# A change to a kernel

A Trainium2 kernel in raw Bass. Each change is traced through the code before it is run; then its result is given, and at the end why.

## The inputs

The reference program's inputs, by name, type and shape:

~~~text
L0_attn_hidden_states: float32 [4, 1024, 128]
L0_attn_Wq: float32 [128, 128]
L0_attn_bq: float32 [128]
L0_attn_Wk: float32 [8, 128]
L0_attn_Wv: float32 [8, 128]
L0_attn_bv: float32 [8]
L0_attn_Wo: float32 [128, 128]
L0_attn_bo: float32 [128]
L0_ffn_w_gate: int32 [384, 128]
L0_ffn_w_up: int32 [384, 128]
L0_ffn_w_down: int32 [128, 384]
L1_attn_Wq: float32 [128, 128]
L1_attn_bq: float32 [128]
L1_attn_Wk: float32 [128, 128]
L1_attn_bk: float32 [128]
L1_attn_Wv: float32 [128, 128]
L1_attn_bv: float32 [128]
L1_attn_Wo: float32 [128, 128]
L1_attn_bo: float32 [128]
L1_attn_beta: float32 [1]
L1_ffn_w_gate: int32 [384, 128]
L1_ffn_w_up: int32 [384, 128]
L1_ffn_w_down: int32 [128, 384]
~~~

## The kernel

This version passes the check below. Parts that the changes do not touch are left out, as marked.

~~~python
import numpy as np
import concourse.bass as bass
from concourse import mybir
from contextlib import ExitStack
F32 = mybir.dt.float32
BF16 = mybir.dt.bfloat16
I32 = mybir.dt.int32
ACT = mybir.ActivationFunctionType
ALU = mybir.AluOpType
AX = mybir.AxisListType
ds = bass.ds
B, T, D = 4, 1024, 128
P = 128
H0, HD = 16, 8
HID, BLK = 384, 3
NT = B * T // P
TPC = 4
CH = TPC * P
NC = B * T // CH
EPS = 1e-5
W_SCALE = float(np.float32(1.0 / 127.0))
Q_SCALE = HD ** -0.5
HG = 2
HPG = H0 // HG
PAIRS = B * HG
UNITS = 2 * PAIRS
KT = T // P
GROUPS = KT * 2
A_STEPS = TPC * HPG
AHEAD = 12
ROWS = 9 * HD
MROWS = 3
ARENA = 44 * CH
W_Q0, W_O0, W_Q1, W_K1, W_V1, W_O1, W_KV0 = range(7)
W_GATE, W_UP, W_DOWN = (7, 16), (10, 19), (13, 22)
NW = 25
def build(nc, x_in, Wq0, bq0, Wk0, Wv0, bv0, Wo0, bo0, wg0, wu0, wd0,
          Wq1, bq1, Wk1, bk1, Wv1, bv1, Wo1, bo1, beta1, wg1, wu1, wd1, out):
    ctx = ExitStack()
    with ctx:
        def sb(name, shape, dt=F32):
            return ctx.enter_context(nc.sbuf_tensor(name, shape, dt))
        def sem(name):
            return ctx.enter_context(nc.semaphore(name))
        q_scr = nc.dram_tensor("q_scr", [HD, 3, UNITS, HPG, CH], BF16, kind="Internal").ap()
        k_scr = nc.dram_tensor("k_scr", [B, HG, HD, 3, 3 * T], BF16, kind="Internal").ap()
        c_scr = nc.dram_tensor("c_scr", [PAIRS, 2, P, CH], F32, kind="Internal").ap()
        r_scr = nc.dram_tensor("r_scr", [PAIRS, 2, 4, 2, CH], F32, kind="Internal").ap()
        n_scr = nc.dram_tensor("n_scr", [PAIRS, P // HG, T], F32, kind="Internal").ap()
# ... lines 50 to 57 left out
        ones_row = sb("ones_row", [MROWS, T], BF16)
# ... lines 59 to 76 left out
        kb = sb("kb", [P, 2, T], BF16)
# ... lines 78 to 86 left out
        def carve(buffer, at):
            at = [at]
            def part(words):
                at[0] += words
                assert at[0] <= buffer.shape[-1], (at, buffer.shape)
                return buffer[:, at[0] - words:at[0]]
            return part
        part = carve(arena, 0)
        v_all = part(PAIRS * KT * 64).rearrange("p (i k s c) -> p i k s c", i=PAIRS, k=KT, s=2)
        qf = part(NC * CH).rearrange("p (c t) -> p c t", c=NC)
        nat_words = part(NW * D)
        int_words = part(18 * D)
# ... lines 99 to 103 left out
        q_parts = part(3 * CH).bitcast(BF16).rearrange("p (s n t) -> p s n t", s=2, n=3)
        y_sb = part(2 * CH).rearrange("p (s t) -> p s t", s=2)
        hid0 = nat_words[:, 0:2 * BLK * CH].rearrange("p (s n t) -> p s n t", s=2, n=BLK)
        silu0 = int_words[:, 0:2 * CH].rearrange("p (s t) -> p s t", s=2)
        up0 = part(2 * CH).rearrange("p (s t) -> p s t", s=2)
# ... lines 109 to 111 left out
        def two(n=1):
            return part(2 * n * CH).rearrange("p (s n t) -> p s n t", s=2, n=n)[:, :, 0 if n == 1 else slice(0, n), :]
        hid1, silu1, up1 = two(BLK), two(), two()
        (s_q, s_qn, s_k, s_kn, kv, kvn, c_kv, c_kvn, c_k, c_kn, p1, p2, p3, p4, attn) = (
            two() for _ in range(15))
# ... lines 117 to 122 left out
        ps = ctx.enter_context(nc.psum_tensor("ps", [P, 8, CH], F32))
        ident_ready = sem("ident_ready")
        consts_ready = sem("consts_ready")
        x_loaded = [sem(f"x_loaded{n}") for n in range(NC)]
        w_loaded = sem("w_loaded")
        wi_loaded = sem("wi_loaded")
        small_loaded = sem("small_loaded")
        stack_zeros = sem("stack_zeros")
        kb_ones = sem("kb_ones")
        wz_ready = sem("wz_ready")
        w_cast = sem("w_cast")
# ... lines 134 to 176 left out
        gu_done = [sem(f"gu_done{n}") for n in range(2)]
        gu_taken = [sem(f"gu_taken{n}") for n in range(2)]
        h_ready = [sem(f"h_ready{n}") for n in range(2)]
        y_done = [sem(f"y_done{n}") for n in range(2)]
        y_taken = sem("y_taken")
        x_added = [sem(f"x_added{n}") for n in range(2)]
        cn_loaded = sem("cn_loaded")
# ... lines 184 to 201 left out
        def wait(eng, s, count):
            if not isinstance(count, int) or count > 0:
                eng.wait_ge(s, count)
        def address(eng, *aps):
            for ap in aps:
                if not isinstance(ap.offset, int):
                    eng.compute_val(ap.offset * mybir.dt.size(ap.dtype))
        def pairs(eng, body, first, last):
            for i in range(first):
                body(i)
            with eng.Fori(first, PAIRS - last) as i:
                body(i)
            for i in range(PAIRS - last, PAIRS):
                body(i)
        def batches(eng, body):
            body(0)
            with eng.Fori(1, B - 1) as b:
                body(b)
            body(B - 1)
        def is_first(b):
            return isinstance(b, int) and b == 0
        def is_last(b):
            return isinstance(b, int) and b == B - 1
        def is_last_pair(i):
            return isinstance(i, int) and i == PAIRS - 1
        def b_bank(i, g, k):
            if is_last_pair(i) and (g > A_OVER or g == A_OVER and k >= 2):
                return (4, 5, 0, 1)[k]
            return 4 + k % 2
        @block.sync
        def _(sp):
            for c in range(NC):
                sp.dma_start(xres[:, c * TPC:(c + 1) * TPC, :],
                             x_in.rearrange("b t d -> (b t) d")[c * CH:(c + 1) * CH, :]
                             .rearrange("(n p) d -> p n d", p=P)).then_inc(x_loaded[c], 16)
            def store_k(b, g, stored):
                src = k_parts[32 * b:32 * b + HD, :, :].rearrange("p n t -> p (n t)").unsqueeze(1)
                sp.dma_start(k_scr[b, g, :, :, :], src.broadcast_to([HD, 3, 3 * T])).then_inc(stored, 16)
            def store_q(c, g):
                b, tc = divmod(c, 2)
                rows = slice(HPG * HD * g, HPG * HD * (g + 1))
                sp.wait_ge(q_step, 4 * c + 4)
                for m in range(3):
                    dst = q_scr[:, m, 2 * (HG * b + g) + tc, :, :].rearrange("d h t -> h d t")
                    sp.dma_start(dst, q_parts[rows, tc, m, :]).then_inc(q_stored[tc][g], 16)
            def stacks(q_dst, k_dst, i, par):
                q_src = q_rd[:, ds(2 * i + par, 1), :].broadcast_to([3 * HD, 3, HPG * CH])
                k_src = k_rd[ds(i, 1)].squeeze(0)
                address(sp, q_src, k_src)
                return [(q_dst[0:ROWS, par, :, :].rearrange("p h t -> p (h t)"), q_src), (k_dst[0:ROWS, par, :], k_src)]
            def load_a(i, par):
                u = 2 * i + par
                moves = stacks(qa, ka, i, par)
                wait(sp, a_scores, A_STEPS * (u - 1))
                for dst, src in moves:
                    sp.dma_start(dst, src).then_inc(a_in[par], 16)
            def load_b(i, par):
                u = 2 * i + par
                moves = stacks(qb, kb, i, par)
                moves.append((v_st[:, par, :, :, :].rearrange("p k s c -> p (k s c)"),
                              v_all[:, ds(i, 1), :, :, :].rearrange("p i k s c -> p (i k s c)")))
                wait(sp, pv_done, GROUPS * (u - 1))
                for dst, src in moves:
                    sp.dma_start(dst, src).then_inc(b_in[par], 16)
            def load_m(i, par):
                u = 2 * i + par
                sp.wait_ge(nm_step, 4 * u + 4)
                for p in range(MROWS):
                    sp.dma_start(qb[ROWS + p:ROWS + p + 1, par, :, :],
                                 nm_parts[:, par, p, :]).then_inc(m_in[par], 16)
            def store_ctx(i, par):
                dst = c_scr[ds(i, 1), par, :, :].squeeze(0)
                address(sp, dst)
                sp.wait_ge(ctx_taken, 2 * i + par + 1)
                sp.dma_start(dst, ctx_raw[:, par, :]).then_inc(ctx_stored[par], 16)
            def load_sums(p):
                src = c_scr[ds(p, 1), :, :, :]
                src = bass.AP(tensor=c_scr.tensor, offset=src.offset + 16 * CH,
                              ap=[[32 * CH, 8], [64, 16], [1, 64]])
                address(sp, src)
                for n in range(2):
                    sp.wait_ge(ctx_stored[n], 16 * (p + 1))
                sp.dma_start(sums[:, :], src).then_inc(sums_in, 16)
            def store_rsum(p):
                dst = r_scr[ds(p, 1)].squeeze(0).rearrange("u g s (a t) -> (u g s a) t", t=64)
                address(sp, dst)
                sp.wait_ge(rsum_ready, p + 1)
                sp.dma_start(dst, rsum[:, :]).then_inc(rsum_stored, 16)
            def load_ctx(p):
                moves = []
                for par in range(2):
                    for s in range(2):
                        rows = slice(32 * s, 32 * s + 32)
                        moves.append((ctx_in[rows, par, :], c_rd[ds(p, 1), par, :, 8 * s:8 * s + 8, :].squeeze(0)))
                        moves.append((rec_in[rows, par, :], r_scr[ds(p, 1), par, :, s, :].squeeze(0).unsqueeze(1)
                                      .broadcast_to([4, HD, CH])))
                address(sp, *(src for _, src in moves))
                sp.wait_ge(rsum_stored, 16 * (p + 1))
                for dst, src in moves:
                    sp.dma_start(dst, src).then_inc(ctx_loaded, 16)
            def store_ctx_n(p):
                dst = n_scr[ds(p, 1)].squeeze(0)
                address(sp, dst)
                sp.wait_ge(ctx_n_ready, p + 1)
                sp.dma_start(dst, ctx_n.rearrange("p u t -> p (u t)")).then_inc(ctx_n_stored, 16)
            sp.wait_ge(kb_ones, 32)
            sp.wait_ge(k_done, 1)
            store_k(0, 0, k_stored[0])
            store_q(0, 0)
            sp.wait_ge(k_stored[0], 16)
            sp.wait_ge(q_stored[0][0], 48)
            load_a(0, 0)
            store_q(1, 0)
            sp.wait_ge(q_stored[1][0], 48)
            load_a(0, 1)
            sp.wait_ge(v_ones, 3)
            sp.wait_ge(v_all_ready, 8)
            load_b(0, 0)
            for b in range(B):
                for g in range(HG):
                    if b or g:
                        store_k(b, g, k_stored[1])
            for c in range(2):
                store_q(c, 1)
            for c in range(2, NC):
                for g in range(HG):
                    store_q(c, g)
            load_m(0, 0)
            sp.wait_ge(k_stored[1], 16 * (B * HG - 1))
            for tc in range(2):
                for g in range(HG):
                    sp.wait_ge(q_stored[tc][g], 48 * B)
            load_a(1, 0)
            def load_cn(b):
                src = n_scr[ds(2 * b, 2)].rearrange("i r t -> (i r) t")
                if b == 0:
                    sp.wait_ge(a_scores, A_STEPS * UNITS)
                sp.wait_ge(ctx_n_stored, 16 * min(2 * b + 2, PAIRS))
                wait(sp, proj_done, 2 * b)
                sp.dma_start(cn, src).then_inc(cn_loaded, 16)
            def during(i):
                last = isinstance(i, int) and i + 1 >= PAIRS
                last2 = isinstance(i, int) and i + 2 >= PAIRS
                if not is_first(i):
                    store_ctx(i - 1, 1)
                load_b(i, 1)
                if not is_first(i):
                    load_sums(i - 1)
                if not last:
                    load_a(i + 1, 1)
                if not is_first(i):
                    store_rsum(i - 1)
                if last:
                    load_cn(0)
                load_m(i, 1)
                if not is_first(i):
                    load_ctx(i - 1)
                store_ctx(i, 0)
                if not last:
                    load_b(i + 1, 0)
                if not last2:
                    load_a(i + 2, 0)
                if not is_first(i):
                    store_ctx_n(i - 1)
                if not last:
                    load_m(i + 1, 0)
            pairs(sp, during, 1, 2)
            def store(b, tc):
                dst = out[ds(b, 1), tc * CH:(tc + 1) * CH, :].squeeze(0).rearrange("(n p) d -> p n d", p=P)
                address(sp, dst)
                sp.wait_ge(x_added[1], 2 * b + tc + 1)
                sp.dma_start(dst, result[:, tc, :, :]).then_inc(out_stored[tc], 16)
            load_cn(1)
            store_ctx(PAIRS - 1, 1)
            load_sums(PAIRS - 1)
            store_rsum(PAIRS - 1)
            load_ctx(PAIRS - 1)
            store_ctx_n(PAIRS - 1)
            for b in range(2, B + 2):
                if b < B:
                    load_cn(b)
                for tc in range(2):
                    store(b - 2, tc)
            for tc in range(2):
                sp.wait_ge(out_stored[tc], 16 * B)
        def add_y0(pool, c):
            pool.wait_ge(y_taken, c + 1)
            pool.wait_ge(x_biased, c + 1)
            tiles = xres[:, TPC * c:TPC * (c + 1), :]
            nc.gpsimd.tensor_tensor(tiles, tiles, y_sb[:, c % 2, :].rearrange("p (n d) -> p n d", d=D),
                                    ALU.add).then_inc(x_added[0], 1)
        @block.gpsimd
        def _(pool):
            nc.gpsimd.memset(ident[:, :], 0.0).then_inc(ident_ready, 1)
            pool.wait_ge(ident_ready, 1)
            nc.gpsimd.affine_select(out=ident[:, :], in_=ident[:, :], compare_op=ALU.not_equal, fill=1.0,
                                    base=0, pattern=[[-1, P]], channel_multiplier=1).then_inc(ident_ready, 1)
            nc.gpsimd.memset(ones_row[:, :], 1.0).then_inc(consts_ready, 1)
            nc.gpsimd.memset(ones[:, :], 1.0).then_inc(consts_ready, 1)
            pool.wait_ge(wz_ready, 1)
            def col(v):
                return v.rearrange("(d a) -> d a", a=1)
            pool.dma_start(bq0c, col(bq0)).then_inc(small_loaded, 16)
            for b in range(B):
# ... lines 406 to 416 left out
            nc.gpsimd.memset(v_all[:, :, :, :, :], 0.0).then_inc(v_ones, 1)
            for stack in (kb, ka, qa, qb):
                nc.gpsimd.memset(stack[:].bitcast(F32), 0.0).then_inc(stack_zeros, 1)
            pool.wait_ge(v_ones, 1)
            for s in range(2):
                nc.gpsimd.memset(v_all[:, :, :, s, 16 + s:17 + s], 1.0).then_inc(v_ones, 1)
            pool.wait_ge(small_loaded, 16 * 15)
            def bias_x(c):
                pool.wait_ge(xn_ready, TPC * (c + 1))
                tiles = xres[:, TPC * c:TPC * (c + 1), :]
                nc.gpsimd.tensor_tensor(tiles, tiles, bo_b[:, 0, :].unsqueeze(1).broadcast_to([P, TPC, D]),
                                        ALU.add).then_inc(x_biased, 1)
            def hidden(layer, c, tc, act_g, up, hid):
                wait(pool, y_done[layer], c - 1)
                for k in range(BLK):
                    n = BLK * c + k
                    slot = (BLK * tc + k) % 2
                    pool.wait_ge(gu_taken[layer], 2 * n + 2)
                    nc.gpsimd.tensor_tensor(hid[:, tc, k, :], act_g[:, slot, :], up[:, slot, :],
                                            ALU.mult).then_inc(h_ready[layer], 1)
            for c in range(NC):
                hidden(0, c, c % 2, silu0, up0, hid0)
                bias_x(c)
                if c:
                    add_y0(pool, c - 1)
            add_y0(pool, NC - 1)
            def normalise(p):
                pool.wait_ge(ctx_loaded, 128 * (p + 1))
                wait(pool, ctx_n_stored, 16 * p)
                nc.gpsimd.tensor_tensor(ctx_n, ctx_in, rec_in, ALU.mult).then_inc(ctx_n_ready, 1)
# ... lines 447 to 449 left out
            def combine(b, tc):
                c = 2 * b + tc
                n = 6 * c
                pool.wait_ge(scans, 4 * c + 4)
                wait(pool, attn_ready, c - 1)
                for a, (dst, other, runs) in enumerate(((p3, p4, (c_k, c_kn)), (p1, p2, (c_kv, c_kvn)))):
                    for d, q, run in ((dst, s_q, runs[0]), (other, s_qn, runs[1])):
                        nc.gpsimd.tensor_tensor(d[:, tc, :], q[:, tc, :], run[:, tc, :],
                                                ALU.mult).then_inc(pool_step, 1)
                    pool.wait_ge(pool_step, n + 3 * a + 2)
                    nc.gpsimd.tensor_tensor(dst[:, tc, :], dst[:, tc, :], other[:, tc, :],
                                            ALU.add).then_inc(pool_step, 1)
            def mix(b):
                for tc in range(2):
                    hidden(1, 2 * b + tc, tc, silu1, up1, hid1)
                    combine(b, tc)
            batches(pool, mix)
        @block.scalar
        def _(act):
            act.wait_ge(wz_ready, 1)
            for s, w in ((W_Q0, Wq0), (W_O0, Wo0), (W_Q1, Wq1), (W_K1, Wk1), (W_V1, Wv1), (W_O1, Wo1)):
                act.dma_start(w_nat[:, s, :], w).then_inc(w_loaded, 16)
            act.dma_start(w_nat[0:HD, W_KV0, :], Wk0).then_inc(w_loaded, 16)
            act.dma_start(w_nat[HD:2 * HD, W_KV0, :], Wv0).then_inc(w_loaded, 16)
            for n, (g, u, d) in enumerate(((wg0, wu0, wd0), (wg1, wu1, wd1))):
                at = 9 * n
                act.dma_start(w_int[:, at:at + 3, :], g.rearrange("(n p) d -> p n d", p=P)).then_inc(wi_loaded, 16)
                act.dma_start(w_int[:, at + 3:at + 6, :], u.rearrange("(n p) d -> p n d", p=P)).then_inc(wi_loaded, 16)
                act.dma_start(w_int[:, at + 6:at + 9, :], d.rearrange("p (n d) -> p n d", d=D)).then_inc(wi_loaded, 16)
            act.wait_ge(stats_step, 2 * NT + 1)
            nc.scalar.activation(rstd[:, :], vare[:, :], ACT.Sqrt).then_inc(std_ready, 1)
            act.wait_ge(consts_ready, 2)
            act.wait_ge(stack_zeros, 4)
            for par in range(2):
                act.dma_start(kb[ROWS:ROWS + MROWS, par, :], ones_row[:, :]).then_inc(kb_ones, 16)
            for g in range((NW + 3) // 4):
                n = min(4, NW - 4 * g)
                act.wait_ge(w_turned, g + 1)
                nc.scalar.copy(wT[:, 4 * g:4 * g + n, :], ps[:, g % 2, 0:n * D].rearrange("p (n d) -> p n d", d=D)
                               ).then_inc(w_ready, 1)
            def silu_and_up(layer, n, at, banks, act_g, up):
                slot = at % 2
                wait(act, h_ready[layer], n - 1)
                for r in range(2):
                    act.wait_ge(gu_done[layer], 2 * n + r + 1)
                    src = ps[:, banks[(2 * at + r) % 3], :]
                    if r == 0:
                        nc.scalar.activation(act_g[:, slot, :], src, ACT.Silu).then_inc(gu_taken[layer], 1)
                    else:
                        nc.scalar.copy(up[:, slot, :], src).then_inc(gu_taken[layer], 1)
            for c in range(NC):
                act.wait_ge(x_turned, c + 1)
                nc.scalar.copy(xnT[:, c * CH:(c + 1) * CH], ps[:, 2 + c % 2, :]).then_inc(xnT_ready, 1)
                if c % 2 and c // 2 in range(1, 1 + EARLY):
                    silu_and_up(0, c // 2 - 1, c // 2 - 1, GU0_BANKS, silu0, up0)
            act.wait_ge(small_loaded, 16 * 15)
            for h in range(2):
                act.wait_ge(kv_proj, h + 1)
                nc.scalar.activation(kvT[:, h * CH:(h + 1) * CH], ps[:, 6 + h, :], ACT.Identity,
                                     bias=kvbc).then_inc(kvT_ready, 1)
            act.wait_ge(bq_scaled, 1)
            for c in range(NC):
                act.wait_ge(q_proj, c + 1)
                nc.scalar.activation(qf[:, c, :], ps[:, c % 4, :], ACT.Identity, bias=bq0c,
                                     scale=Q_SCALE).then_inc(q_f32, 1)
            def take_y0(c):
                act.wait_ge(y_done[0], c + 1)
                wait(act, x_added[0], c - 1)
                nc.scalar.copy(y_sb[:, c % 2, :], ps[:, 6, :]).then_inc(y_taken, 1)
            for c in range(NC):
                for k in range(EARLY if c == 0 else 0, BLK):
                    silu_and_up(0, BLK * c + k, (BLK * c + k) % (2 * BLK), GU0_BANKS, silu0, up0)
                if c:
                    take_y0(c - 1)
            take_y0(NC - 1)
            nc.scalar.activation(be, be, ACT.Exp).then_inc(be_exp, 1)
            def std1(b):
                act.wait_ge(ln_step, LN_STEPS * b + bt + 1)
                nc.scalar.activation(rstd[:, 0:bt], vare[:, 0:bt], ACT.Sqrt).then_inc(std1_ready, 1)
            def take_xnT1(b):
                for n in range(2):
                    act.wait_ge(x1_turned, 2 * b + n + 1)
                    nc.scalar.copy(xnT[:, n * CH:(n + 1) * CH], ps[:, 3 - n, :]).then_inc(xnT1_ready, 1)
            def take_ctx(i, par):
                u = 2 * i + par
                act.wait_ge(pv_done, GROUPS * (u + 1))
                wait(act, ctx_stored[par], 16 * i)
                nc.scalar.copy(ctx_raw[:, par, :], ps[:, 6 + par, :]).then_inc(ctx_taken, 1)
            def exps(i):
                for g in range(2 * GROUPS):
                    n = 2 * GROUPS * i + g
                    if g == 1 and not (isinstance(i, int) and i == 0):
                        take_ctx(i - 1, 1)
                    if g == GROUPS + 1:
                        take_ctx(i, 0)
                    wait(act, pv_done, n - 1)
                    for k in range(4):
                        act.wait_ge(b_scores, 4 * n + k + 1)
                        nc.scalar.activation(probs[:, g % 2, k, :], ps[:, b_bank(i, g, k), :],
                                             ACT.Exp).then_inc(exp_done, 1)
                    if is_last_pair(i) and g == STD_AT:
                        std1(0)
                    if is_last_pair(i) and g == TURN_AT:
                        take_xnT1(0)
            pairs(act, exps, 1, 1)
            take_ctx(PAIRS - 1, 1)
            def mix(b):
                for tc in range(2):
# ... lines 558 to 568 left out
                    nc.scalar.activation(s_kn[:, tc, :], ps[:, 1, :], ACT.Sigmoid, bias=nk_bias,
                                         scale=nbe).then_inc(sig_ready, 1)
                    if tc == 1 and not is_last(b):
                        std1(b + 1)
                    for k in range(BLK):
                        silu_and_up(1, BLK * c + k, BLK * tc + k, GU1_BANKS, silu1, up1)
                if not is_last(b):
                    take_xnT1(b + 1)
            batches(act, mix)
        @block.vector
        def _(dve):
            nc.vector.memset(w_nat[:, W_KV0, :], 0.0)
            nc.vector.memset(cols[:, :], 0.0).then_inc(wz_ready, 1)
            def invert_std(r, v, t, s, n):
                nc.vector.reciprocal(r, r).then_inc(s, 1)
                dve.wait_ge(s, n + 1)
                nc.vector.tensor_tensor(t, r, r, ALU.mult).then_inc(s, 1)
                dve.wait_ge(s, n + 2)
                nc.vector.scalar_tensor_tensor(out=t, in0=t, scalar=-0.5, in1=v, op0=ALU.mult,
                                               op1=ALU.mult).then_inc(s, 1)
                dve.wait_ge(s, n + 3)
                nc.vector.scalar_tensor_tensor(out=r, in0=t, scalar=1.5, in1=r, op0=ALU.add,
                                               op1=ALU.mult).then_inc(s, 1)
                dve.wait_ge(s, n + 4)
# ... lines 593 to 626 left out
            def split_q(c):
                s = c % 2
                dve.wait_ge(q_f32, c + 1)
                for g in range(HG):
                    wait(dve, q_stored[s][g], 48 * (c // 2))
                nc.vector.tensor_copy(q_parts[:, s, 0, :], qf[:, c, :]).then_inc(q_step, 1)
                dve.wait_ge(q_step, 4 * c + 1)
                nc.vector.tensor_tensor(q_rest[:, s, :], qf[:, c, :], q_parts[:, s, 0, :],
                                        ALU.subtract).then_inc(q_step, 1)
                dve.wait_ge(q_step, 4 * c + 2)
                nc.vector.tensor_copy(q_parts[:, s, 1, :], q_rest[:, s, :]).then_inc(q_step, 1)
                dve.wait_ge(q_step, 4 * c + 3)
                nc.vector.tensor_tensor(q_parts[:, s, 2, :], q_rest[:, s, :], q_parts[:, s, 1, :],
                                        ALU.subtract).then_inc(q_step, 1)
# ... lines 641 to 650 left out
            def max_step(a, pos):
                par, s = divmod(pos, A_STEPS)
                tt, h = divmod(s, HPG)
                dve.wait_ge(a_scores, a + 1)
                slot = 2 * (pos % 2)
                nc.vector.tensor_reduce(negmax[:, par, h, tt:tt + 1], ps[:, slot:slot + 2, :], AX.XY,
                                        ALU.max, negate=True).then_inc(max_taken, 1)
            def split_max(i, par, step):
                u = 2 * i + par
                src = ps[0:32, 6 + par, 0:P]
                parts = nm_parts[:, par, :, :]
                if step == 0:
                    wait(dve, m_in[par], 48 * i)
                    dve.wait_ge(negmax_turned, u + 1)
                    nc.vector.tensor_copy(parts[:, 0, :], src).then_inc(nm_step, 1)
                    return
                dve.wait_ge(nm_step, 4 * u + step)
                if step == 1:
                    nc.vector.tensor_tensor(nm_rest[:, :], src, parts[:, 0, :], ALU.subtract).then_inc(nm_step, 1)
                if step == 2:
                    nc.vector.tensor_copy(parts[:, 1, :], nm_rest[:, :]).then_inc(nm_step, 1)
                if step == 3:
                    nc.vector.tensor_tensor(parts[:, 2, :], nm_rest[:, :], parts[:, 1, :],
                                            ALU.subtract).then_inc(nm_step, 1)
            for a in range(START_A):
                max_step(a, a)
                if 0 <= a - TURN_MAX_FIRST - 1 < 4:
                    split_max(0, 0, a - TURN_MAX_FIRST - 1)
                if a % 4 == 1 and a // 4 + 2 < NC:
                    split_q(a // 4 + 2)
            def invert_sums(p):
                dve.wait_ge(sums_in, 16 * (p + 1))
                wait(dve, rsum_stored, 16 * p)
                nc.vector.reciprocal(rsum[:, :], sums[:, :]).then_inc(rsum_ready, 1)
            def maxima(i):
                for g in range(2 * GROUPS):
                    for r in range(2):
                        x = START_A + 2 * g + r
                        a = 2 * A_STEPS * i + x
                        if not (isinstance(a, int) and a >= UNITS * A_STEPS):
                            max_step(a, x % (2 * A_STEPS))
                        par, step = divmod(2 * (g - TURN_MAX) + r, 2 * GROUPS)
                        if 0 <= step < 4 and not (par and is_last_pair(i)):
                            split_max(i + par, 1 - par, step)
                    if g == 9 and not is_first(i):
                        invert_sums(i - 1)
            pairs(dve, maxima, 1, 1)
# ... lines 698 to 707 left out
            def add_proj(b, n):
                if n == 0:
                    wait(dve, xn1_ready, bt * b)
                    wait(dve, x1_biased, 2 * b)
                dve.wait_ge(proj_done, 2 * b + n + 1)
                nc.vector.tensor_tensor(x1[:, TPC * n:TPC * n + TPC, :], xres[:, ds(bt * b + TPC * n, TPC), :],
                                        ps[:, 3, :].rearrange("p (n d) -> p n d", d=D),
                                        ALU.add).then_inc(proj_added, 1)
# ... lines 716 to 728 left out
            def normalise(b):
                dve.wait_ge(std1_ready, b + 1)
                invert_std(rstd[:, 0:bt], vare[:, 0:bt], tmp32[:, 0:bt], ln_step, LN_STEPS * b + bt + 1)
                wait(dve, x1_turned, 2 * b)
                for t in range(bt):
                    nc.vector.tensor_scalar(xn1[:, t, :], x1[:, t, :], mv1[:, t, 0:1], rstd[:, t:t + 1],
                                            ALU.subtract, ALU.mult).then_inc(xn1_ready, 1)
            def linear_attention(b, tc):
# ... lines 737 to 746 left out
                for dst, k in ((c_kv, kv), (c_kvn, kvn), (c_k, s_k), (c_kn, s_kn)):
                    start = 0.0 if tc == 0 else dst[:, 0, CH - 1:CH]
                    nc.vector.tensor_tensor_scan(dst[:, tc, :], ones[:, :], k[:, tc, :], start,
                                                 ALU.mult, ALU.add).then_inc(scans, 1)
            def divide(b, tc):
                c = 2 * b + tc
                dve.wait_ge(pool_step, 6 * c + 3)
                nc.vector.reciprocal(p4[:, tc, :], p3[:, tc, :]).then_inc(rden_ready, 1)
                dve.wait_ge(pool_step, 6 * c + 6)
                wait(dve, y_done[1], c - 1)
                dve.wait_ge(rden_ready, c + 1)
                nc.vector.tensor_tensor(attn[:, tc, :], p1[:, tc, :], p4[:, tc, :], ALU.mult).then_inc(attn_ready, 1)
            def add_y1(tc, b):
                wait(dve, out_stored[tc], 16 * b)
                dve.wait_ge(x1_biased, 2 * b + 2)
                dve.wait_ge(y_done[1], 2 * b + tc + 1)
                nc.vector.tensor_tensor(result[:, tc, :, :], xres[:, ds(bt * b + TPC * tc, TPC), :],
                                        ps[:, 7, :].rearrange("p (n d) -> p n d", d=D),
                                        ALU.add).then_inc(x_added[1], 1)
# ... lines 766 to 770 left out
            def mix(b):
                if not is_last(b):
                    add_proj(b + 1, 0)
                linear_attention(b, 0)
                if not is_first(b):
                    divide(b - 1, 1)
                    add_y1(0, b - 1)
                if not is_last(b):
                    add_proj(b + 1, 1)
                    statistics(b + 1)
                linear_attention(b, 1)
                if not is_last(b):
                    normalise(b + 1)
                divide(b, 0)
                if not is_first(b):
                    add_y1(1, b - 1)
            batches(dve, mix)
            divide(B - 1, 1)
            for tc in range(2):
                add_y1(tc, B - 1)
        @block.tensor
        def _(pe):
            def turn(dst, src):
                return nc.tensor.transpose(dst, src, ident[:, :])
            pe.wait_ge(ident_ready, 2)
            pe.wait_ge(w_loaded, 16 * 8)
            pe.wait_ge(wz_ready, 1)
            for g in range((NW + 3) // 4):
                if g == 1:
                    pe.wait_ge(w_cast, 1)
                wait(pe, w_ready, g - 1)
                for n in range(4 * g, min(4 * g + 4, NW)):
                    last = turn(ps[:, g % 2, (n % 4) * D:(n % 4 + 1) * D], w_nat[:, n, :])
                last.then_inc(w_turned, 1)
            def gate_or_up(layer, n, at, bank, rhs):
                k, r = at // 2 % BLK, at % 2
                wait(pe, gu_taken[layer], n - 2)
                nc.tensor.matmul(ps[:, bank, :], wT[:, (W_GATE, W_UP)[r][layer] + k, :], rhs,
                                 start=True, stop=True).then_inc(gu_done[layer], 1)
            def swiglu0(n):
                c, r = divmod(n, 2 * BLK + TPC)
                if r < 2 * BLK and c < NC:
                    n = 2 * BLK * c + r
                    if n == 2 * EARLY:
                        pe.wait_ge(v_all_ready, 8)
                    gate_or_up(0, n, n % (4 * BLK), GU0_BANKS[n % 3], xnT[:, c * CH:(c + 1) * CH])
                elif r >= 2 * BLK and c > 0:
                    t = r - 2 * BLK
                    if t == 0:
                        pe.wait_ge(h_ready[0], BLK * c)
                        wait(pe, y_taken, c - 1)
                    for k in range(BLK):
                        last = nc.tensor.matmul(ps[:, 6, t * D:(t + 1) * D], hid0[:, (c - 1) % 2, k, t * P:(t + 1) * P],
                                                wT[:, W_DOWN[0] + k, :], start=(k == 0), stop=(k == BLK - 1))
                    if t == TPC - 1:
                        last.then_inc(y_done[0], 1)
            for c in range(NC):
                pe.wait_ge(xn_ready, TPC * (c + 1))
                wait(pe, xnT_ready, c - 1)
                for n in range(TPC):
                    last = turn(ps[:, 2 + c % 2, n * P:(n + 1) * P], xn[:, TPC * c + n, :])
                last.then_inc(x_turned, 1)
                if 2 <= c < 2 + 2 * EARLY:
                    if c == 2:
                        pe.wait_ge(w_ready, 4)
                        pe.wait_ge(xnT_ready, 1)
                    swiglu0(c - 2)
            pe.wait_ge(w_ready, (NW + 3) // 4)
            pe.wait_ge(xnT_ready, NC)
            pe.wait_ge(gu_taken[0], 2 * EARLY)
            for h in range(2):
                for b in range(B):
                    last = nc.tensor.matmul(ps[32 * b:32 * b + 32, 6 + h, :], wT[:, W_KV0, 0:32],
                                            xnT[:, b * T + h * CH:b * T + (h + 1) * CH], start=True, stop=True)
                last.then_inc(kv_proj, 1)
            for c in range(NC):
                wait(pe, q_f32, c - 3)
                nc.tensor.matmul(ps[:, c % 4, :], wT[:, W_Q0, :], xnT[:, c * CH:(c + 1) * CH],
                                 start=True, stop=True).then_inc(q_proj, 1)
                if c == 3:
                    pe.wait_ge(kvT_ready, 2)
                    for h in range(2):
                        for n in range(4):
                            k = 4 * h + n
                            last = turn(ps[:, 6 + h, n * P:(n + 1) * P], kvT[:, k * P:(k + 1) * P])
                        last.then_inc(v_turned, 1)
            pieces = (NC + 1) * (2 * BLK + TPC)
            def project_ctx(b, n):
                if n == 0:
                    pe.wait_ge(cn_loaded, 16 * (b + 1))
                    wait(pe, xnT1_ready, 2 * b)
                else:
                    pe.wait_ge(proj_added, 2 * b + 1)
                for t in range(TPC):
                    last = nc.tensor.matmul(ps[:, 3, t * D:(t + 1) * D],
                                            cn[:, n * CH + t * P:n * CH + (t + 1) * P], wT[:, W_O0, :],
                                            start=True, stop=True)
                last.then_inc(proj_done, 1)
            def turn_xn1(b, n):
                pe.wait_ge(xn1_ready, bt * b + TPC * (n + 1))
                if n == 0:
                    pe.wait_ge(proj_added, 2 * b + 2)
                else:
                    wait(pe, kv_ready, 4 * b)
                for t in range(TPC):
                    last = turn(ps[:, 3 - n, t * P:(t + 1) * P], xn1[:, n * TPC + t, :])
                last.then_inc(x1_turned, 1)
            def a_step(a, pos, loads):
                par, s = divmod(pos, A_STEPS)
                tt, h = divmod(s, HPG)
                if s == 0:
                    pe.wait_ge(a_in[par], A_LOADS * (loads + 1))
                wait(pe, max_taken, a - 1)
                for half in range(2):
                    last = nc.tensor.matmul(ps[:, 2 * (pos % 2) + half, :], qa[:, par, h, tt * P:(tt + 1) * P],
                                            ka[:, par, half * CH:(half + 1) * CH], start=True, stop=True)
                last.then_inc(a_scores, 1)
            def turn_max(i, par):
                u = 2 * i + par
                pe.wait_ge(max_taken, A_STEPS * (u + 1))
                if is_first(u):
                    pe.wait_ge(y_taken, NC)
                wait(pe, ctx_taken, u - 1)
                turn(ps[0:32, 6 + par, 0:P], negmax[:, par, :, :].rearrange("p h t -> p (h t)")
                     ).then_inc(negmax_turned, 1)
            def b_pair(i, g, k2):
                n = 2 * GROUPS * i + g
                par, u_g = divmod(g, GROUPS)
                kt, slot = divmod(u_g, 2)
                if u_g == 0 and k2 == 0:
                    pe.wait_ge(b_in[par], B_LOADS * (i + 1))
                    pe.wait_ge(m_in[par], 48 * (i + 1))
                for j in range(2):
                    k = 2 * k2 + j
                    if is_last_pair(i) and (g > A_OVER or g == A_OVER and k2 == 1):
                        if g == A_OVER and j == 0:
                            pe.wait_ge(max_taken, A_STEPS * UNITS)
                        else:
                            wait(pe, exp_done, 4 * n + k - 3)
                    else:
                        wait(pe, exp_done, 4 * n + k - 1)
                    nc.tensor.matmul(ps[:, b_bank(i, g, k), :], kb[:, par, kt * P:(kt + 1) * P],
                                     qb[:, par, 4 * slot + 2 * k2 + j, :], start=True, stop=True
                                     ).then_inc(b_scores, 1)
            def pv(i, g):
                n = 2 * GROUPS * i + g
                par, u_g = divmod(g, GROUPS)
                kt, slot = divmod(u_g, 2)
                pe.wait_ge(exp_done, 4 * n + 4)
                if u_g == 0:
                    pe.wait_ge(nm_step, 4 * (2 * i + par) + 4)
                for q in range(4):
                    last = nc.tensor.matmul(ps[32 * q:32 * q + 32, 6 + par, :], v_st[:, par, kt, slot, :],
                                            probs[:, g % 2, q, :], start=(u_g == 0), stop=(u_g == GROUPS - 1))
                last.then_inc(pv_done, 1)
            for n in range(2 * EARLY, PIECES_FIRST):
                swiglu0(n)
            done = PIECES_FIRST
            pe.wait_ge(q_f32, NC)
            for a in range(START_A):
                a_step(a, a, 0)
                upto = PIECES_FIRST + (pieces - PIECES_FIRST) * (a + 1) // PIECES_STEPS
                for n in range(done, min(upto, pieces)):
                    swiglu0(n)
                done = max(done, upto)
                if a == TURN_MAX_FIRST:
                    turn_max(0, 0)
            pe.wait_ge(kb_ones, 32)
            pe.wait_ge(gu_taken[0], 2 * BLK * NC)
            def main(i):
                for g in range(2 * GROUPS):
                    b_pair(i, g, 0)
                    if g > 0:
                        pv(i, g - 1)
                    elif not (isinstance(i, int) and i == 0):
                        pv(i - 1, 2 * GROUPS - 1)
                    b_pair(i, g, 1)
                    if g == TURN_MAX:
                        turn_max(i, 1)
                    if g == GROUPS + TURN_MAX and not is_last_pair(i):
                        turn_max(i + 1, 0)
                    if is_last_pair(i) and g in (PROJECT_AT, PROJECT_AT + 2):
                        project_ctx(0, (g - PROJECT_AT) // 2)
                    if is_last_pair(i) and g == TURN_AT:
                        for n in range(2):
                            turn_xn1(0, n)
                    for r in range(2):
                        x = START_A + 2 * g + r
                        a = 2 * A_STEPS * i + x
                        if isinstance(a, int) and a >= UNITS * A_STEPS:
                            continue
                        a_step(a, x % (2 * A_STEPS), i + 1)
            pairs(pe, main, 1, 1)
            pv(PAIRS - 1, 2 * GROUPS - 1)
            def qkv(b, tc):
                c = 2 * b + tc
                rhs = xnT[:, tc * CH:(tc + 1) * CH]
                if tc == 0:
                    pe.wait_ge(xnT1_ready, 2 * b + 2)
                if not is_first(c):
                    pe.wait_ge(sig_ready, 4 * c - 2)
                nc.tensor.matmul(ps[:, 0, :], wT[:, W_Q1, :], rhs, start=True, stop=True).then_inc(qk1_done, 1)
                wait(pe, sig_ready, 4 * c)
                nc.tensor.matmul(ps[:, 1, :], wT[:, W_K1, :], rhs, start=True, stop=True).then_inc(qk1_done, 1)
                wait(pe, kv_ready, 2 * c)
                nc.tensor.matmul(ps[:, 2, :], wT[:, W_V1, :], rhs, start=True, stop=True).then_inc(v1_done, 1)
            def gates_and_ups(b, tc):
                for r in range(2 * BLK):
                    at = 2 * BLK * tc + r
                    gate_or_up(1, 4 * BLK * b + at, at, GU1_BANKS[at % 3], xnT[:, tc * CH:(tc + 1) * CH])
            def project(b, tc):
                c = 2 * b + tc
                pe.wait_ge(h_ready[1], BLK * (c + 1))
                pe.wait_ge(attn_ready, c + 1)
                wait(pe, x_added[1], c)
                for n in range(TPC):
                    dst = ps[:, 7, n * D:(n + 1) * D]
                    for k in range(BLK):
                        nc.tensor.matmul(dst, hid1[:, tc, k, n * P:(n + 1) * P], wT[:, W_DOWN[1] + k, :],
                                         start=(k == 0), stop=False)
                    last = nc.tensor.matmul(dst, attn[:, tc, n * P:(n + 1) * P], wT[:, W_O1, :],
                                            start=False, stop=True)
                last.then_inc(y_done[1], 1)
            pe.wait_ge(ctx_taken, UNITS)
            pe.wait_ge(wdiff_ready, 6)
            def mix(b):
                qkv(b, 0)
                if not is_last(b):
                    project_ctx(b + 1, 0)
                if not is_first(b):
                    project(b - 1, 0)
                gates_and_ups(b, 0)
                if not is_last(b):
                    project_ctx(b + 1, 1)
                qkv(b, 1)
                if not is_first(b):
                    project(b - 1, 1)
                gates_and_ups(b, 1)
                if not is_last(b):
                    for n in range(2):
                        turn_xn1(b + 1, n)
            batches(pe, mix)
            for tc in range(2):
                project(B - 1, tc)
A_LOADS, B_LOADS = 16 * 2, 16 * 3
TURN_MAX_FIRST = A_STEPS + 2
START_A = A_STEPS + AHEAD
EARLY = 2
PIECES_STEPS = 32
PIECES_FIRST = 20
GU0_BANKS, GU1_BANKS = (4, 5, 7), (4, 5, 6)
TURN_MAX = 11
A_OVER = 11
PROJECT_AT, STD_AT, TURN_AT = 13, 17, 21
LN_STEPS = 2 * TPC + 1 + 4
_INS = ['L0_attn_hidden_states', 'L0_attn_Wq', 'L0_attn_bq', 'L0_attn_Wk', 'L0_attn_Wv', 'L0_attn_bv',
        'L0_attn_Wo', 'L0_attn_bo', 'L0_ffn_w_gate', 'L0_ffn_w_up', 'L0_ffn_w_down', 'L1_attn_Wq',
        'L1_attn_bq', 'L1_attn_Wk', 'L1_attn_bk', 'L1_attn_Wv', 'L1_attn_bv', 'L1_attn_Wo', 'L1_attn_bo',
        'L1_attn_beta', 'L1_ffn_w_gate', 'L1_ffn_w_up', 'L1_ffn_w_down']
def kernel(**inputs):
    import numpy as _np
    import concourse.bacc as _bacc
    from concourse import mybir as _mybir
    from concourse.bass_utils import run_bass_kernel_spmd as _run
    nc = _bacc.Bacc("TRN2", target_bir_lowering=False, num_devices=1)
    arrays, args = {}, []
    for name in _INS:
        a = _np.ascontiguousarray(inputs[name])
        arrays[f"in_{name}_dram"] = a
        args.append(nc.dram_tensor(f"in_{name}_dram", a.shape, _mybir.dt.from_np(a.dtype), kind="ExternalInput").ap())
    args.append(nc.dram_tensor("out_0_dram", (B, T, D), F32, kind="ExternalOutput").ap())
    build(nc, *args)
    r = _run(nc, [arrays], core_ids=[0])
    return r.results[0]["out_0_dram"]
~~~

## The check

Each version is built for the chip and then run in the instruction-level simulator with its race detector on. The run must end, and the outputs must be finite and agree with the reference within bounds. A version can fail by a data race, a semaphore race, a deadlock, NaN or inf, wrong values, a read of memory that it has not written, or a refusal by the build. The simulator fills memory that was never written with NaN and refuses most reads of bytes that still belong to an earlier tile.

## Change 1, to the kernel above

~~~diff
--- before.py
+++ after.py
@@ -224,6 +224,8 @@
             return isinstance(b, int) and b == B - 1
         def is_last_pair(i):
             return isinstance(i, int) and i == PAIRS - 1
+        def y0_bank(c):
+            return 6 if c < NC - 1 else 4
         def b_bank(i, g, k):
             if is_last_pair(i) and (g > A_OVER or g == A_OVER and k >= 2):
                 return (4, 5, 0, 1)[k]
@@ -304,16 +306,22 @@
                 address(sp, dst)
                 sp.wait_ge(ctx_n_ready, p + 1)
                 sp.dma_start(dst, ctx_n.rearrange("p u t -> p (u t)")).then_inc(ctx_n_stored, 16)
-            sp.wait_ge(kb_ones, 32)
+            sp.wait_ge(consts_ready, 2)
+            sp.wait_ge(stack_zeros, 4)
+            for par in range(2):
+                sp.dma_start(kb[ROWS:ROWS + MROWS, par, :], ones_row[:, :]).then_inc(kb_ones, 16)
             sp.wait_ge(k_done, 1)
             store_k(0, 0, k_stored[0])
             store_q(0, 0)
             sp.wait_ge(k_stored[0], 16)
+            sp.wait_ge(kb_ones, 32)
             sp.wait_ge(q_stored[0][0], 48)
             load_a(0, 0)
             store_q(1, 0)
             sp.wait_ge(q_stored[1][0], 48)
             load_a(0, 1)
+            for c in range(2):
+                store_q(c, 1)
             sp.wait_ge(v_ones, 3)
             sp.wait_ge(v_all_ready, 8)
             load_b(0, 0)
@@ -321,8 +329,6 @@
                 for g in range(HG):
                     if b or g:
                         store_k(b, g, k_stored[1])
-            for c in range(2):
-                store_q(c, 1)
             for c in range(2, NC):
                 for g in range(HG):
                     store_q(c, g)
@@ -377,11 +383,12 @@
             store_rsum(PAIRS - 1)
             load_ctx(PAIRS - 1)
             store_ctx_n(PAIRS - 1)
-            for b in range(2, B + 2):
-                if b < B:
-                    load_cn(b)
-                for tc in range(2):
-                    store(b - 2, tc)
+            load_cn(2)
+            for b in range(B):
+                store(b, 0)
+                if b == 0:
+                    load_cn(3)
+                store(b, 1)
             for tc in range(2):
                 sp.wait_ge(out_stored[tc], 16 * B)
         def add_y0(pool, c):
@@ -478,10 +485,6 @@
                 act.dma_start(w_int[:, at + 6:at + 9, :], d.rearrange("p (n d) -> p n d", d=D)).then_inc(wi_loaded, 16)
             act.wait_ge(stats_step, 2 * NT + 1)
             nc.scalar.activation(rstd[:, :], vare[:, :], ACT.Sqrt).then_inc(std_ready, 1)
-            act.wait_ge(consts_ready, 2)
-            act.wait_ge(stack_zeros, 4)
-            for par in range(2):
-                act.dma_start(kb[ROWS:ROWS + MROWS, par, :], ones_row[:, :]).then_inc(kb_ones, 16)
             for g in range((NW + 3) // 4):
                 n = min(4, NW - 4 * g)
                 act.wait_ge(w_turned, g + 1)
@@ -515,7 +518,7 @@
             def take_y0(c):
                 act.wait_ge(y_done[0], c + 1)
                 wait(act, x_added[0], c - 1)
-                nc.scalar.copy(y_sb[:, c % 2, :], ps[:, 6, :]).then_inc(y_taken, 1)
+                nc.scalar.copy(y_sb[:, c % 2, :], ps[:, y0_bank(c), :]).then_inc(y_taken, 1)
             for c in range(NC):
                 for k in range(EARLY if c == 0 else 0, BLK):
                     silu_and_up(0, BLK * c + k, (BLK * c + k) % (2 * BLK), GU0_BANKS, silu0, up0)
@@ -676,7 +679,7 @@
                 max_step(a, a)
                 if 0 <= a - TURN_MAX_FIRST - 1 < 4:
                     split_max(0, 0, a - TURN_MAX_FIRST - 1)
-                if a % 4 == 1 and a // 4 + 2 < NC:
+                if a % 4 == 2 and a // 4 + 2 < NC:
                     split_q(a // 4 + 2)
             def invert_sums(p):
                 dve.wait_ge(sums_in, 16 * (p + 1))
@@ -811,16 +814,19 @@
                 c, r = divmod(n, 2 * BLK + TPC)
                 if r < 2 * BLK and c < NC:
                     n = 2 * BLK * c + r
-                    if n == 2 * EARLY:
+                    if n == 2 * EARLY + 1:
                         pe.wait_ge(v_all_ready, 8)
                     gate_or_up(0, n, n % (4 * BLK), GU0_BANKS[n % 3], xnT[:, c * CH:(c + 1) * CH])
                 elif r >= 2 * BLK and c > 0:
                     t = r - 2 * BLK
                     if t == 0:
                         pe.wait_ge(h_ready[0], BLK * c)
-                        wait(pe, y_taken, c - 1)
+                        if c < NC:
+                            wait(pe, y_taken, c - 1)
+                        else:
+                            pe.wait_ge(gu_taken[0], 2 * BLK * NC)
                     for k in range(BLK):
-                        last = nc.tensor.matmul(ps[:, 6, t * D:(t + 1) * D], hid0[:, (c - 1) % 2, k, t * P:(t + 1) * P],
+                        last = nc.tensor.matmul(ps[:, y0_bank(c - 1), t * D:(t + 1) * D], hid0[:, (c - 1) % 2, k, t * P:(t + 1) * P],
                                                 wT[:, W_DOWN[0] + k, :], start=(k == 0), stop=(k == BLK - 1))
                     if t == TPC - 1:
                         last.then_inc(y_done[0], 1)
@@ -889,7 +895,7 @@
                 u = 2 * i + par
                 pe.wait_ge(max_taken, A_STEPS * (u + 1))
                 if is_first(u):
-                    pe.wait_ge(y_taken, NC)
+                    pe.wait_ge(y_taken, NC - 1)
                 wait(pe, ctx_taken, u - 1)
                 turn(ps[0:32, 6 + par, 0:P], negmax[:, par, :, :].rearrange("p h t -> p (h t)")
                      ).then_inc(negmax_turned, 1)
@@ -937,14 +943,19 @@
                     turn_max(0, 0)
             pe.wait_ge(kb_ones, 32)
             pe.wait_ge(gu_taken[0], 2 * BLK * NC)
+            pe.wait_ge(y_taken, NC)
             def main(i):
                 for g in range(2 * GROUPS):
                     b_pair(i, g, 0)
+                    deep = is_last_pair(i) and g > A_OVER
+                    if deep:
+                        b_pair(i, g, 1)
                     if g > 0:
                         pv(i, g - 1)
                     elif not (isinstance(i, int) and i == 0):
                         pv(i - 1, 2 * GROUPS - 1)
-                    b_pair(i, g, 1)
+                    if not deep:
+                        b_pair(i, g, 1)
                     if g == TURN_MAX:
                         turn_max(i, 1)
                     if g == GROUPS + TURN_MAX and not is_last_pair(i):
@@ -1016,7 +1027,7 @@
 TURN_MAX_FIRST = A_STEPS + 2
 START_A = A_STEPS + AHEAD
 EARLY = 2
-PIECES_STEPS = 32
+PIECES_STEPS = 38
 PIECES_FIRST = 20
 GU0_BANKS, GU1_BANKS = (4, 5, 7), (4, 5, 6)
 TURN_MAX = 11
~~~

### Trace

1. Hunks in order.
 - `y0_bank(c)`: layer-0 output bank is 6, or 4 for chunk 7.
 - SP now issues the two `kb` ones DMAs, after `consts_ready` 2 and `stack_zeros` 4. Its `kb_ones` wait moves to just before `load_a(0, 0)`. `store_q(0,1)` and `store_q(1,1)` move ahead of the `v_ones` wait.
 - SP tail: `load_cn(3)` sits between `store(0, 0)` and `store(0, 1)`.
 - ACT loses the two waits and the ones DMAs; `take_y0` reads `y0_bank(c)`.
 - DVE `split_q` moves from `a % 4 == 1` to `== 2`.
 - PE: the `v_all_ready` wait moves from n=4 to n=5. The last down-projection waits `gu_taken[0]` 48 and writes bank 4. `turn_max(0,0)` waits `y_taken` 7, and `y_taken` 8 is waited before `main`.
 - PE `main`: in the last pair with g>11, `b_pair(i,g,1)` precedes `pv(i,g-1)`.
 - `PIECES_STEPS` goes from 32 to 38.

2. Piece schedule. `pieces` = 9*10 = 90, and `upto` = 20 + 70*(a+1)//38. At a=0 this is 21, at a=18 it is 55, at a=34 it is 20+64 = 84, at a=35 86, at a=36 88, at a=37 90. `START_A` = 32+12 = 44, so every piece is issued before `main`. Chunk 6's down-projection is pieces 76..79 and chunk 7's is 86..89.

3. Could `turn_max(0, 0)` at a = 34 wait for something PE issues only later? It needs `y_taken` 7, so `take_y0(6)`. `y_done[0]` 7 comes from piece 79, already issued. ACT reaches `take_y0(6)` after the silus of chunk 7, whose gate and up matmuls are pieces 70..75, also issued. Those silus need `h_ready[0]` up to 22; Pool's `hidden(0,7)` needs `y_done[0]` 6. `take_y0(6)` needs `x_added[0]` 5, so `add_y0(4)`, which needs `y_taken` 5. The chain ends. A wait for 8 here would have hung, but the line now says `NC - 1`.

4. Is bank 6 clear for that transpose? Its last layer-0 use is chunk 6, and `y_taken` 7 is attached to the copy that read it. Chunk 7 uses bank 4. DVE's `split_max(0,0,..)` reads bank 6 at a=35 and 36, while PE pieces 86..89 write bank 4: different banks. `pv` into bank 6 later waits `nm_step` 4.

5. Bank 4 for chunk 7. Gates and ups use banks 4, 5 and 7, and there are 48 of them. Piece 86 has `pe.wait_ge(gu_taken[0], 2 * BLK * NC)`, so every ACT read of bank 4 has completed. The 48th increment comes from `silu_and_up` n=23, needing `h_ready[0]` 22: `hidden(0,7)` k=0 gives 22. No cycle. Dropping `y_taken` 7 at this point is safe because the bank differs. ACT reads bank 4 after `y_done[0]` 8, and the slot `y_sb[:,1]` is guarded by `x_added[0]` 6. The next writer of bank 4 is `b_pair(0,0,0)`, after `pe.wait_ge(y_taken, NC)`. Each quarter is a self-contained start..stop group, so clearing the bank's written-bits costs nothing.

6. `v_all_ready` moved. Gate n=4 uses `GU0_BANKS[1]` = 5; n=5 uses `GU0_BANKS[2]` = 7. The V transposes sit in banks 6 and 7, so the first conflicting write is n=5, where the wait now stands. Bank 5's former content was n=1, and PE has already waited `gu_taken[0]` 4. Bank 6's first down-projection is piece 16, later in program order. ACT for n=4 reads bank `banks[(2*2+0)%3]` = 5, matching. Its destination `silu0` slot 0 was already used early, and is guarded by `h_ready` 1.

7. Ones DMAs on SP. They write `kb` rows 72..74 in both halves. The waits `stack_zeros` 4 and `consts_ready` 2 cover the `kb` memset and `ones_row`. `load_a` writes `qa` and `ka`, memset by Pool: SP's own wait on all four memsets orders it. `load_b` writes `kb` rows 0..71, disjoint from the ones rows. PE waits `kb_ones` 32 before `main`, the total of two increments of 16, so no partial completion can satisfy it.
 The waits removed from ACT: do later ACT instructions touch memset memory? The printed ACT code writes wT, xnT, silu0, up0, kvT, qf, y_sb and probs, none of them a stack, `ones` or `ones_row`; biases wait `small_loaded`. `v_all` is not written by ACT before `mix`. SP now depends on less than before, since the old path went through `stats_step`. Pool lines 406 to 416 are left out, but they had to finish before the old waits as well.

8. Moved `store_q(0,1)` and `store_q(1,1)`. They need `q_step` 4 and 8; `store_q(1, 0)` has already required 8. DVE `split_q(2)` waits `q_stored[0][0]` and `[0][1]` at 48, and these are all six stores of chunk 0. `store_q(2,*)` needs `q_step` 12, after that DVE wait, so the counts cannot mix. The data goes to units not read by `load_a(0,*)`.

9. `split_q` at a=2,6,10,14,18,22 gives c = 2..7; at a=26 the index is 8 and is excluded. All six remain. No `split_max` step coincides (35..38). SP then passes the stores and reaches `load_m(0,0)`, which needs `nm_step` 4, produced by a=38. PE is not waiting on SP in a=0..43 beyond `a_in`, which both early `load_a` calls supply.

10. Deep order in the last pair, n = 224+g. At g=12, k=0 waits `exp_done` 4n-3: the previous group's bank 4 is read. k=3 waits 4n: bank 1 is read. Can ACT supply 4n before `pv(g-1)`? `exps` for g-1 waits `pv_done` n-2, and PE has issued `pv(g-2)`, making n-1. Enough. At g=17, `b_pair` k=3 needs only the exps of 16, requiring `pv_done` 239; `pv(15)` gave 240. ACT's `take_ctx(7,0)` needs 240 too. `probs` parity: exps of g+1 wait for `pv(g-1)`.

11. Inserts in that pair: `std1(0)` after g=17 depends on projections issued at g=13 and 15, and `take_xnT1(0)` after g=21 on `turn_xn1` issued in PE's own g=21. Neither needs a `pv` that is now later. `statistics` and parts of `mix` are partly left out; their order is unchanged. Score banks 4, 5, 0 and 1 avoid 3 and 2 used there.

12. SP tail. `load_cn(3)` waits `proj_done` 6, from `project_ctx(2,1)` in PE `mix(1)`. Before it PE needs `cn_loaded` 48 (`load_cn(2)`, issued first), `project(0,0)` and `proj_added` 5 from DVE's first act in `mix(1)`. None needs `store(0, 1)`. DVE first needs `out_stored[1]` 16 in `add_y1(1, 1)`, during `mix(2)`; SP has issued `store(0,1)` by then. `store(0, 0)` needs `y_done[1]` 1, also after `load_cn(2)`. The overwrite of `cn` follows `proj_done` 6, so its readers have finished. Stores still number four per `tc`, and the final waits of 64 are met.

13. Weighing. The riskiest new access is chunk 7's output in bank 4, between the gates and the first B scores; `gu_taken[0]` 48 closes the front and `pe.wait_ge(y_taken, NC)` the back. The riskiest wait is `turn_max(0,0)` amid stretched pieces, closed by `NC - 1` with piece 79 issued. No fault was found; the forecast is a pass, with small doubt left for the omitted lines.

Verdict before the run: it passes the check (chance of passing: 92 in 100).

### Result

The version passed the check.

## Why change 1 passed

A near version deadlocked:

~~~text
DeadlockException: Deadlock detected!
simulate(): machine quiescent with 47 timeline(s) still parked — deadlock:
  core 0 I-2738: parked on SemWait { wait: SyncWait { sync_type: semaphore, id: 152, ant_name: Some("a_scores"), wait_mode: sem_ge_imm, wait_value: Some(1), wait_reg: None }, receive_overhead_ns: 7 }
  core 0 I-3931: parked on SemWait { wait: SyncWait { sync_type: semaphore, id: 146, ant_name: Some("a_in0"), wait_mode: sem_ge_imm, wait_value: Some(32), wait_reg: None }, receive_overhead_ns: 29 }
[cut]
~~~

From that version to this one (the hunks that bear on the fault; 11 others are left out):

~~~diff
--- before.py
+++ after.py
@@ -305,5 +307,4 @@
                 sp.wait_ge(ctx_n_ready, p + 1)
                 sp.dma_start(dst, ctx_n.rearrange("p u t -> p (u t)")).then_inc(ctx_n_stored, 16)
-            sp.wait_ge(kb_ones, 32)
             sp.wait_ge(consts_ready, 2)
             sp.wait_ge(stack_zeros, 4)
@@ -314,4 +315,5 @@
             store_q(0, 0)
             sp.wait_ge(k_stored[0], 16)
+            sp.wait_ge(kb_ones, 32)
             sp.wait_ge(q_stored[0][0], 48)
             load_a(0, 0)
~~~

The easiest place to break was the handover of the `kb` ones rows from ACT to SP. SP now issues the only two DMAs that increment `kb_ones`, 16 each. The passing version issues them first and puts `sp.wait_ge(kb_ones, 32)` just before `load_a(0, 0)`, so the wait has both increments behind it in SP's program. The DMAs need only `consts_ready` 2 and `stack_zeros` 4.

The near version kept `sp.wait_ge(kb_ones, 32)` in front of those DMAs. SP then waits for a count that only its own later instructions can supply. This rule comes from the code: an engine runs its stream in order, and nothing else printed increments `kb_ones`.

The message fits. `load_a(0, 0)` is never issued, so I-3931 stays parked on `a_in0` for 32 (`A_LOADS`), likely PE in `a_step`. I-2738 stays parked on `a_scores` for 1, likely DVE in `max_step`. The SP wait is not in the uncut part.

The other tight place is `turn_max(0, 0)` at a = 34, when pieces through 83 are issued and chunk 7's 86..89 are not. `pe.wait_ge(y_taken, NC - 1)` fits that order. Keeping `NC` with the new piece counts would hang (not run).

On a chip. No chip run of this version is shown, and a pass in the simulator leaves that open.

The trace in hindsight. The forecast was right. Step 7 checked the moved ones DMAs and step 13 weighed the whole, but step 7 never asked whether SP's own `kb_ones` wait comes after its two DMAs, which is the place the near version broke. Its list of ACT writes is also incomplete: `rstd`, `be`, `ctx_raw`, `silu1`, `up1` and `s_kn` are printed too. Step 9's remark that PE waits on SP only through `a_in` holds for direct waits alone: PE also waits `max_taken`, and DVE's `split_q` between those steps waits `q_stored`, which SP's stores raise. Steps 3 and 5 closed the bank 4 move soundly. The result settles for the simulator the doubts over Pool lines 406 to 416 (step 7) and over `statistics` and `mix` (step 11), which rested on left-out lines.

To carry over. When the DMAs that raise a semaphore move to another engine's queue, check that any wait on that semaphore already in that queue comes after them, since a wait that was sound for another engine's increments becomes a wait on itself.
